# A change to a kernel

A Trainium2 kernel in raw Bass. Each change is traced through the code before it is run; then its result is given, and at the end why.

## The inputs

From the reference program:

~~~python
kernel_name = 'mk_conv_seq_d1_conv_nchw256_r4_8aa79f'
~~~

The reference program's inputs, by name, type and shape:

~~~text
x: float32 [16, 64, 16, 16]
L0_conv_norm1_g: float32 [64]
L0_conv_norm1_b: float32 [64]
L0_conv_in_w: float32 [192, 64]
L0_conv_in_b: float32 [192]
L0_conv_out_w: float32 [64, 64]
L0_conv_out_b: float32 [64]
L0_conv_proj_w: float32 [64, 64]
L0_conv_proj_b: float32 [64]
L0_conv_norm2_g: float32 [64]
L0_conv_norm2_b: float32 [64]
L0_conv_fc1_w: float32 [256, 64]
L0_conv_fc1_b: float32 [256]
L0_conv_fc2_w: float32 [64, 256]
L0_conv_fc2_b: float32 [64]
~~~

## The kernel

This version passes the check below. Parts that the changes do not touch are left out, as marked.

~~~python
from contextlib import ExitStack
import numpy as np
import concourse.bass as bass
from concourse import mybir
F32 = mybir.dt.float32
BF16 = mybir.dt.bfloat16
ALU = mybir.AluOpType
ACT = mybir.ActivationFunctionType
AX = mybir.AxisListType
B, C, HH, WW = 16, 64, 16, 16
WIN, SHIFT = 8, 4
HEADS = 8
D = C // HEADS
HIDDEN = 4 * C
EPS = 1e-6
P = 128
TOK = HH * WW
TILES = B // 2
L = WIN * WIN
BLK = TOK // P
GRP = BLK * 2
SLOTS = 4
RG = SLOTS * D
M2 = HIDDEN // P
STEP = 2 * TOK
STEPS = TILES // 2
ALL = TILES * TOK
QB = 4
VB = 5
AHEAD = 3
NV = 10
B1, BQK, QS, BV, OUTB, PROJB, B2, FC2B, FC1B = 0, 1, 2, 3, 4, 5, 6, 7, 8
E_VEC = 0
E_SEL = E_VEC + NV
E_SPREAD = E_SEL + 4
E_ONES = E_SPREAD + 8
E_SLOT = E_ONES + 2
E_ROW = E_SLOT + SLOTS
E_G1 = E_ROW + 2
E_IN = E_G1 + 2
EARLY = E_IN + 3 * C
LATE = HIDDEN + M2 * C + 2 * P + C
def swin_block_kernel(nc, x_tok_d, x_ch_d, early_d, ident_d, late_d, out_d):
    ctx = ExitStack()
    with ctx:
        def sb(name, shape, dtype=F32):
            return ctx.enter_context(nc.sbuf_tensor(name, shape, dtype))
        def bank(name, n=1):
            return ctx.enter_context(nc.psum_tensor(name, [P, n, 512], F32))
        def sem(name):
            return ctx.enter_context(nc.semaphore(name))
# ... lines 52 to 54 left out
        ident_sb = sb("ident_sb", [P, P])
        ident = ident_sb[:]
        late = sb("late", [P, LATE])
        vec = early[:, E_VEC:E_VEC + NV]
        sel4 = early[:, E_SEL:E_SEL + 4]
        spread8 = early[:, E_SPREAD:E_SPREAD + 8]
        ones2 = early[:, E_ONES:E_ONES + 2]
        slot_mask = early[:, E_SLOT:E_SLOT + SLOTS]
        row_mask = early[:, E_ROW:E_ROW + 2]
        g1 = early[:, E_G1:E_G1 + 1]
        g2 = early[:, E_G1 + 1:E_G1 + 2]
        w_in_t = early[:, E_IN:EARLY]
        w_fc1_t = late[:, 0:HIDDEN]
        w_fc2_t = late[:, HIDDEN:HIDDEN + M2 * C]
        w_v_x = late[0:C, HIDDEN + M2 * C:HIDDEN + M2 * C + P]
        out_w_x = late[0:C, HIDDEN + M2 * C + P:HIDDEN + M2 * C + 2 * P]
        proj_w_t = late[0:C, HIDDEN + M2 * C + 2 * P:LATE]
        mean_w = sb("mean_w", [P, P])
        w_scaled = sb("w_scaled", [P, 3 * C])
        w_qkv = sb("w_qkv", [P, 3 * C])
        b_qk = sb("b_qk", [P, 1])
        b_v = sb("b_v", [P, 1])
        w_out = sb("w_out", [P, 2, C])
        b_out = sb("b_out", [P, 1])
        w_fc1_s = sb("w_fc1_s", [P, HIDDEN])
        w_fc1 = sb("w_fc1", [P, HIDDEN])
        b_fc1 = sb("b_fc1", [P, M2])
        minus_sel = sb("minus_sel", [P, 4, L], BF16)
        zeros = sb("zeros", [P, P])
        stats1 = sb("stats1", [P, 2, GRP, 6])
        mv1 = sb("mv1", [P, 2, GRP, 2])
        var1 = sb("var1", [P, 2, GRP])
        rstd1 = sb("rstd1", [P, 2, GRP])
        minus_half = sb("minus_half", [P, GRP])
        xhat = sb("xhat", [P, 2, TOK])
        xn = sb("xn", [P, 2, TOK])
        qk = sb("qk", [P, QB, 2, TOK])
        masked = sb("masked", [P, QB, SLOTS, 2, TOK])
        vz = sb("vz", [P, VB, 2, BLK, HEADS, 4 * D])
        row_max = sb("row_max", [P, 2, 32])
        max_t = sb("max_t", [P, 2, 32])
        max_x = sb("max_x", [P, 2, 2, TOK], BF16)
        probs = sb("probs", [P, 2, 1024])
        sums = sb("sums", [P, 16, 32])
        recip = sb("recip", [P, 16, 2])
        attn_tok = sb("attn_tok", [P, 16, 16])
        attn = sb("attn", [P, TOK])
        y_all = sb("y_all", [P, ALL])
        y_sq = sb("y_sq", [P, TOK])
        y_part = sb("y_part", [P, TOK])
        y_mean = sb("y_mean", [P, BLK, 2])
        y_msq = sb("y_msq", [P, BLK, 2])
        y_var = sb("y_var", [P, BLK, 2])
        rstd2 = sb("rstd2", [P, BLK, 2])
        rstd2_x = sb("rstd2_x", [P, 2, BLK, P])
        z_all = sb("z_all", [P, ALL])
        hidden = sb("hidden", [P, 2, M2, 2, STEP])
        result = sb("result", [P, 2, STEP])
        ps_s = bank("ps_s", 2)
        ps_t = bank("ps_t", 2)
        ps_m = bank("ps_m", 2)
        ps_u = bank("ps_u")
        ps_o = bank("ps_o")
        early_loaded = sem("early_loaded")
        ident_loaded = sem("ident_loaded")
        late_loaded = sem("late_loaded")
        xch_loaded = sem("xch_loaded")
        zeros_set = sem("zeros_set")
        half_set = sem("half_set")
        mean_w_set = sem("mean_w_set")
        masked_zeroed = [sem(f"masked_zeroed{i}") for i in range(QB)]
        vz_zeroed = sem("vz_zeroed")
        vz_zeroed_act = sem("vz_zeroed_act")
        vz_zeroed_dve = sem("vz_zeroed_dve")
        vz_set = sem("vz_set")
        bias_product_done = sem("bias_product_done")
        b_qk_made = sem("b_qk_made")
        w_in_scaled = sem("w_in_scaled")
        w_in_mean_done = sem("w_in_mean_done")
        w_qkv_made = sem("w_qkv_made")
        minus_sel_made = sem("minus_sel_made")
        late_products_done = sem("late_products_done")
        late_weights_made = sem("late_weights_made")
        w_fc1_scaled = sem("w_fc1_scaled")
        w_fc1_mean_done = sem("w_fc1_mean_done")
        w_fc1_made = sem("w_fc1_made")
        x_stats_done = sem("x_stats_done")
        x_moments_done = sem("x_moments_done")
        x_var_done = sem("x_var_done")
        x_rstd_done = sem("x_rstd_done")
        x_scaled = sem("x_scaled")
        x_first_var_done = sem("x_first_var_done")
# ... lines 147 to 189 left out
        XTOK = [(0, 1), (1, 2), (2, 4), (4, 8)]
        def bf16_high(ap):
            return ap.bitcast(BF16).rearrange("q (i b) -> q i b", b=2)[:, :, 1]
        def xtok_load(k):
            return next(i for i, (a, b) in enumerate(XTOK) if a <= k < b)
        def tile_ok(k):
            return 0 <= k < TILES
        def tokens(k):
            return slice(k * TOK, (k + 1) * TOK)
        def score_bank(k, w):
            return ps_t if k == 0 and w == 1 else ps_s
        def scores_t_bank(k, w):
            return ps_m if k >= TILES - 3 and w == 1 else ps_t
        SPLIT = (TILES - 5, TILES - 4)
        def store_parts(s):
            return [(0, STEP // 2), (STEP // 2, STEP)] if s == STEPS - 1 else [(0, STEP)]
        def spread_bank(k):
            if k < TILES - 4:
                return ps_m[:, 1, :]
            return (ps_u[:, 0, 0:], ps_u[:, 0, TOK:], ps_o[:, 0, 0:], ps_o[:, 0, TOK:])[k - TILES + 4]
        def fc1_bank(s, m):
            return (ps_s, ps_t, ps_m)[(2 * s + m) % 3]
        def fc2_bank(s, a=0):
            return ps_o if s == 2 else ps_m if a else ps_u
        block = ctx.enter_context(nc.Block())
        @block.sync
        def _(sp):
            def mask_heads(k, dst, src, done, heads=SLOTS):
                b = k % QB
                sp.wait_ge(qk_copied, k + 1)
                if k < QB:
                    sp.wait_ge(masked_zeroed[k], 1)
                else:
                    sp.wait_ge(scores_shifted, 2 * (k - QB) + 2)
                for h in range(heads):
                    sp.dma_start(masked[dst + h:dst + C:SLOTS, b, h], qk[src + h:src + C:SLOTS, b]).then_inc(done, 16)
            for i, (a, b) in enumerate(XTOK[:2]):
                sp.dma_start(x_tok[:, a * TOK:b * TOK], x_tok_d[:, a * TOK:b * TOK]).then_inc(xtok_loaded[i], 16)
            mask_heads(0, C, 0, q_masked[0], 2)
            for k in range(1, TILES):
                mask_heads(k, 0, C, k_masked[k % QB], 2 if k in (1, 2) else SLOTS)
                mask_heads(k, C, 0, q_masked[k % QB])
            for s in range(STEPS):
# ... lines 233 to 235 left out
            for s in range(STEPS):
                sp.wait_ge(stored[s], 16 * len(store_parts(s)))
        @block.tensor
        def _(pe):
            def warm_up(products, ps=ps_t):
                for _ in range(products):
                    nc.tensor.matmul(ps[:, 0, 0:P], zeros[:], zeros[:], start=True, stop=True)
            def x_transpose(k):
                if k == 0:
                    pe.wait_ge(x_first_scaled, 1)
                    pe.wait_ge(ident_loaded, 16)
                else:
                    pe.wait_ge(x_scaled, k)
                if k >= 1:
                    pe.wait_ge(v_copied, 2 * k)
                for n in range(BLK):
                    ins = nc.tensor.transpose(ps_m[:, 0, n * P:(n + 1) * P],
                                              xhat[:, k % 2, n * P:(n + 1) * P], ident)
                ins.then_inc(x_transposed, 1)
            def project_qk(k):
                pe.wait_ge(xn_copied, k + 1)
                if k >= 2 * AHEAD + 1:
                    pe.wait_ge(z_done, k - 2 * AHEAD)
                for w in range(2):
                    r = slice(C * w, C * w + C)
                    for s in range(2):
                        ins = nc.tensor.matmul(ps_m[C * s:C * s + C, w, 0:TOK], w_qkv[r, C * s:C * s + C],
                                               xn[r, k % 2, :], start=True, stop=True, tile_position=(C * w, C * s))
                ins.then_inc(qk_projected, 1)
            def project_v(k):
                if k == 0:
                    pe.wait_ge(qk_copied, 1)
                for n in range(BLK):
                    for w in range(2):
                        r = slice(C * w, C * w + C)
                        for u in range(2):
                            t = slice((2 * n + u) * L, (2 * n + u + 1) * L)
                            ins = nc.tensor.matmul(ps_m[C * u:C * u + C, w, TOK + n * C:TOK + (n + 1) * C],
                                                   xn[r, k % 2, t], w_qkv[r, 2 * C:3 * C],
                                                   start=True, stop=True, tile_position=(C * w, C * u))
                ins.then_inc(v_projected, 1)
            def project_qkv(k):
                project_qk(k)
                project_v(k)
            def score_unit(ps, base, stationary, k, w, n, g, u):
                b = k % QB
                r = base + RG * g
                t = slice((2 * n + u) * L, (2 * n + u + 1) * L)
                o = L * (u if base else u ^ g)
                return nc.tensor.matmul(ps[o:o + L, g, n * TOK:(n + 1) * TOK], qk[r:r + RG, b, w, t],
                                        masked[r:r + RG, b, :, w, t], start=(n == 0), stop=True,
                                        skip_group_check=True, tile_position=(r, o))
            def scores_ready(k, w):
                if k == 0:
# ... lines 290 to 297 left out
            def scores_t_ready(k, w):
# ... lines 299 to 304 left out
                if k + w >= 1 and scores_t_bank(k, w) is ps_t:
                    pe.wait_ge(probs_done, 2 * k + w - (k > TILES - 3))
                if scores_t_bank(k, w) is ps_m:
                    pe.wait_ge(z_done, k - 3)
                    if k == TILES - 3:
# ... lines 310 to 312 left out
            def scores(k, w):
                scores_ready(k, w)
                for n in range(BLK):
                    for g in range(2):
                        for u in range(2):
                            ins = score_unit(score_bank(k, w), 0, qk, k, w, n, g, u)
                ins.then_inc(scores_done, 1)
            def scores_both(k, w, j, v):
                scores_ready(k, w)
                scores_t_ready(j, v)
                for n in range(BLK):
                    for g in range(2):
                        for u in range(2):
                            ins = score_unit(ps_s, 0, qk, k, w, n, g, u)
                    if n == BLK - 1:
                        ins.then_inc(scores_done, 1)
                    for g in range(2):
                        for u in range(2):
                            score_unit(scores_t_bank(j, v), C, qk, j, v, n, g, u)
            def scores_t(j, w):
                scores_t_ready(j, w)
                for n in range(BLK):
                    for g in range(2):
                        for u in range(2):
                            score_unit(scores_t_bank(j, w), C, qk, j, w, n, g, u)
            def shift_scores(k, w):
# ... lines 339 to 341 left out
                for e in range(2):
                    for g in range(2):
                        for u in range(2):
                            r = L * (u ^ g)
                            t4 = scores_t_bank(k, w)[L * u:L * u + L, g, :].rearrange("q (c e i) -> q c e i", c=8, e=2)
                            ins = nc.tensor.matmul(t4[:, :, e, :], minus_sel[r:r + L, 2 * e + g, :],
                                                   max_x[r:r + L, k % 2, w, :].rearrange("q (c i) -> q c i", c=8),
                                                   start=False, stop=True, skip_group_check=True, tile_position=(r, L * u))
                ins.then_inc(scores_shifted, 1)
            def weigh_values(k, w):
                pe.wait_ge(probs_done, 2 * k + w + 1)
                if w == 0:
                    pe.wait_ge(v_copied, 2 * k + 2)
                    if k >= 1:
                        pe.wait_ge(sums_transposed, k)
                    if k in (0, VB - 1):
                        pe.wait_ge(vz_set, 4 if k else 2)
                u5 = ps_u[:, 0, :].rearrange("q (w n e g i) -> q w n e g i", w=2, n=BLK, e=2, g=2)
                for g in range(2):
                    for n in range(BLK):
                        for h in range(SLOTS):
                            c = ((g * BLK + n) * SLOTS + h) * L
                            ins = nc.tensor.matmul(u5[32 * h:32 * h + 32, w, n, :, g, :],
                                                   vz[:, k % VB, w, n, SLOTS * g + h, :], probs[:, w, c:c + L],
                                                   start=True, stop=True, tile_position=(0, 32 * h))
                ins.then_inc(values_weighed, 1)
            def project_out(k):
                pe.wait_ge(attn_done, k + 1)
                if k == 0:
                    pe.wait_ge(late_weights_made, 6)
                    pe.wait_ge(w_fc1_made, 1)
                if k >= 1:
                    pe.wait_ge(y_var_done, k)
                for u in range(2):
                    ins = nc.tensor.matmul(ps_o[C * u:C * u + C, 0, 0:TOK], w_out[:, u, :], attn[:],
                                           start=True, stop=True, tile_position=(0, C * u))
                ins.then_inc(out_projected, 1)
            def y_sum(k):
                pe.wait_ge(y_done, k + 1)
                pe.wait_ge(y_squared, k + 1)
                for w in range(BLK):
                    for s in range(2):
                        for j in range(2):
                            c = w * P + C * j
                            src = y_sq[:, c:c + C] if s else y_all[:, k * TOK + c:k * TOK + c + C]
                            ins = nc.tensor.matmul(ps_o[C * j:C * j + C, 0, 4 * w + 2 * s:4 * w + 2 * s + 2], src, ones2,
                                                   start=True, stop=True, tile_position=(0, C * j))
                ins.then_inc(y_summed, 1)
            def y_spread(k):
# ... lines 391 to 399 left out
                elif k == TILES - 2:
                    pe.wait_ge(y_var_done, TILES)
                for n in range(BLK):
                    ins = nc.tensor.transpose(spread_bank(k)[:, n * P:(n + 1) * P], rstd2_x[:, k % 2, n, :], ident)
                ins.then_inc(y_rstd_spread, 1)
            def fc1(s, m):
# ... lines 406 to 413 left out
                for w in range(2):
                    r = slice(C * w, C * w + C)
                    ins = nc.tensor.matmul(fc1_bank(s, m)[:, w, :], w_fc1[r, m * P:(m + 1) * P],
                                           z_all[r, s * STEP:(s + 1) * STEP],
# ... lines 418 to 434 left out
            def late_products_out():
                pe.wait_ge(late_loaded, 16)
                pe.wait_ge(b_qk_made, 1)
                nc.tensor.matmul(ps_o[:, 0, 0:C], out_w_x, proj_w_t, start=True, stop=True)
                for w in range(2):
                    nc.tensor.matmul(ps_o[C * w:C * w + C, 0, C:C + 1], proj_w_t, vec[0:C, OUTB:OUTB + 1],
                                     start=True, stop=True)
            def late_products_bias():
                for m in range(M2):
                    nc.tensor.matmul(ps_o[:, 0, C + 1 + m:C + 2 + m], w_fc1_t[0:C, m * P:(m + 1) * P],
                                     vec[0:C, B2:B2 + 1], start=True, stop=True)
                nc.tensor.matmul(ps_o[:, 0, C + 3:C + 4], w_v_x, vec[0:C, B1:B1 + 1],
                                 start=True, stop=True).then_inc(late_products_done, 1)
            def fc1_mean():
                pe.wait_ge(w_fc1_scaled, 1)
                pe.wait_ge(late_weights_made, 5)
                nc.tensor.matmul(ps_o[:, 0, TOK:2 * TOK], mean_w[:], w_fc1_s[:],
                                 start=True, stop=True).then_inc(w_fc1_mean_done, 1)
            def bias_of_v():
                pe.wait_ge(late_weights_made, 5)
                for w in range(2):
                    ins = nc.tensor.matmul(ps_o[C * w:C * w + C, 0, C + 4:C + 5], w_out[:, 0, :], b_v[:],
                                           start=True, stop=True)
                ins.then_inc(late_products_done, 1)
# ... lines 459 to 470 left out
            def slot(t):
                more = tile_ok(t + 1)
                if more:
                    scores_both(t + 1, 0, t, 0)
                else:
                    scores_t(t, 0)
                if t == 1:
                    x_transpose(AHEAD + 1)
                if t >= TILES - 2:
                    y_spread(t - AHEAD - 1)
                shift_scores(t, 0)
                if t == 1:
                    weigh_values(0, 1)
                if tile_ok(t + AHEAD):
                    project_qkv(t + AHEAD)
                if t >= 2:
                    weigh_values(t - 1, 1)
                    project_out(t - 2)
                if more:
                    scores_both(t + 1, 1, t, 1)
                else:
                    scores_t(t, 1)
                shift_scores(t, 1)
                if t == 1:
                    fc1_mean()
                    bias_of_v()
                if tile_ok(t + AHEAD + 1):
                    x_transpose(t + AHEAD + 1)
                if AHEAD <= t < TILES - 3:
                    y_spread(t - AHEAD)
                weigh_values(t, 0)
                if t >= 2:
                    y_sum(t - 2)
            pe.wait_ge(zeros_set, 1)
            warm_up(8)
            pe.wait_ge(early_loaded, 16)
            nc.tensor.matmul(ps_o[:, 0, 0:1], w_in_t[0:C, 0:2 * C], vec[0:C, B1:B1 + 1],
                             start=True, stop=True).then_inc(bias_product_done, 1)
            warm_up(3)
            pe.wait_ge(mean_w_set, 1)
            pe.wait_ge(w_in_scaled, 1)
            nc.tensor.matmul(ps_u[:, 0, 0:3 * C], mean_w[:], w_scaled[:],
                             start=True, stop=True).then_inc(w_in_mean_done, 1)
            warm_up(1)
            x_transpose(0)
            warm_up(2)
            pe.wait_ge(w_qkv_made, 1)
            project_qk(0)
            late_products_out()
            warm_up(2)
            project_v(0)
            scores(0, 0)
            x_transpose(1)
            scores(0, 1)
            project_qkv(1)
            warm_up(2, ps_u)
            first_slot()
            for t in range(1, TILES):
                slot(t)
# ... lines 530 to 551 left out
        def _(dve):
            def groups(ap):
                return ap.rearrange("q (n c) -> q n c", n=GRP)
            def ln1_stats(k):
                b = k % 2
                dve.wait_ge(xtok_loaded[xtok_load(k)], 16)
                if k >= 3:
                    dve.wait_ge(x_var_done, k - 2)
                for n in range(GRP):
                    c = k * TOK + n * C
                    nc.vector.bn_stats(stats1[:, b, n, :], x_tok[:, c:c + C]).then_inc(x_stats_done, 1)
                dve.wait_ge(x_stats_done, GRP * k + GRP)
                for n in range(GRP):
                    ins = nc.vector.bn_aggr(mv1[:, b, n, :], stats1[:, b, n, :])
                ins.then_inc(x_moments_done, 1)
            def ln1_var_first():
                dve.wait_ge(x_moments_done, 1)
                nc.vector.tensor_scalar(var1[:, 0, :], mv1[:, 0, :, 1], EPS, None, op0=ALU.add).then_inc(x_first_var_done, 1)
            def ln1_scale_first():
                dve.wait_ge(x_rstd_done, 1)
                nc.vector.tensor_tensor(groups(xhat[:, 0, :]), groups(x_tok[:, tokens(0)]),
                                        rstd1[:, 0, :].unsqueeze(2).to_broadcast([P, GRP, C]),
                                        op=ALU.mult).then_inc(x_first_scaled, 1)
            def find_max(k, w):
                dve.wait_ge(scores_done, 2 * k + w + 1)
                if k >= 1:
                    dve.wait_ge(max_transposed, 2 * k + w - 1)
                nc.vector.tensor_reduce(row_max[:, w, 0:16],
                                        score_bank(k, w)[:].rearrange("q g (h j) -> q (g h) j", j=L),
                                        axis=AX.X, op=ALU.max).then_inc(max_found, 1)
            def split_max(k, w):
                dve.wait_ge(max_found, 2 * k + w + 1)
                nc.vector.tensor_tensor(row_max[:, w, 16:32], row_max[:, w, 0:16], bf16_high(row_max[:, w, 0:16]),
                                        op=ALU.subtract).then_inc(max_split, 1)
            def transpose_max(k, w):
                dve.wait_ge(max_split, 2 * k + w + 1)
                if k >= 1:
                    dve.wait_ge(max_spread, 2 * k + w - 1)
                nc.vector.transpose(max_t[:, w, :], row_max[:, w, :]).then_inc(max_transposed, 1)
            def transpose_sums(k):
                dve.wait_ge(values_weighed, 2 * k + 2)
                if k >= 1:
                    dve.wait_ge(attn_scaled, k)
                nc.vector.transpose(sums[:].rearrange("q n r -> q (n r)"), ps_u[:, 0, :]).then_inc(sums_transposed, 1)
            def invert_sums(k):
                dve.wait_ge(sums_transposed, k + 1)
                nc.vector.reciprocal(recip[:], sums[:, :, 2 * D:2 * D + 2]).then_inc(recip_done, 1)
            def scale_attn(k):
                dve.wait_ge(recip_done, k + 1)
                if k >= 1:
                    dve.wait_ge(attn_done, k)
                nc.vector.tensor_tensor(attn_tok[:].rearrange("q n (u d) -> q n u d", u=2),
                                        sums[:, :, 0:2 * D].rearrange("q n (u d) -> q n u d", u=2),
                                        recip[:].unsqueeze(3).to_broadcast([P, 16, 2, D]),
                                        op=ALU.mult).then_inc(attn_scaled, 1)
            def transpose_attn(k):
                dve.wait_ge(attn_scaled, k + 1)
                if k >= 1:
                    dve.wait_ge(out_projected, k)
                nc.vector.transpose(attn[:], attn_tok[:].rearrange("q n e -> q (n e)")).then_inc(attn_done, 1)
            def residual(k):
                dve.wait_ge(out_projected, k + 1)
                if k == 0:
                    dve.wait_ge(xch_loaded, 16)
                    dve.wait_ge(late_weights_made, 6)
                nc.vector.scalar_tensor_tensor(y_all[:, tokens(k)], ps_o[:, 0, 0:TOK], b_out[:, 0:1], x_ch[:, tokens(k)],
                                               op0=ALU.add, op1=ALU.add).then_inc(y_done, 1)
            def ln2_var(k):
                o = ps_o[:, 0, 0:8].rearrange("q (n s w) -> q n s w", n=BLK, s=2)
                dve.wait_ge(y_summed, k + 1)
                if k >= TILES - 2:
# ... lines 623 to 629 left out
                nc.vector.scalar_tensor_tensor(y_var[:], o[:, :, 1, :], EPS, y_msq[:],
                                               op0=ALU.add, op1=ALU.subtract).then_inc(y_var_done, 1)
            def ln2_scale(k):
                dve.wait_ge(y_rstd_spread, k + 2 if k in (TILES - 4, TILES - 2) else k + 1)
                nc.vector.tensor_tensor(z_all[:, tokens(k)], y_all[:, tokens(k)], spread_bank(k)[:, 0:TOK],
                                        op=ALU.mult).then_inc(z_done, 1)
            def mask_k_first(w):
                if w == 0:
                    dve.wait_ge(qk_first_copied, 1)
                else:
                    dve.wait_ge(qk_copied, 1)
                for h in range(3):
                    ins = nc.vector.tensor_scalar(masked[0:C, 0, h, w], qk[C:P, 0, w], slot_mask[C:P, h:h + 1], None,
                                                  op0=ALU.mult)
                ins.then_inc(k_masked_dve, 1)
            def late_weights():
                dve.wait_ge(late_products_done, 1)
                for u in range(2):
                    nc.vector.tensor_scalar(w_out[:, u, :], ps_o[:, 0, 0:C], row_mask[:, u:u + 1], None,
                                            op0=ALU.mult).then_inc(late_weights_made, 1)
                nc.vector.tensor_tensor(b_fc1[:], ps_o[:, 0, C + 1:C + 1 + M2], vec[:, FC1B:FC1B + M2],
                                        op=ALU.add).then_inc(late_weights_made, 1)
                nc.vector.tensor_tensor(b_out[:], ps_o[:, 0, C:C + 1], vec[:, PROJB:PROJB + 1],
                                        op=ALU.add).then_inc(late_weights_made, 1)
                nc.vector.tensor_tensor(b_v[:], ps_o[:, 0, C + 3:C + 4], vec[:, BV:BV + 1],
                                        op=ALU.add).then_inc(late_weights_made, 1)
            def late_bias():
                dve.wait_ge(late_weights_made, 5)
                dve.wait_ge(late_products_done, 2)
                nc.vector.tensor_tensor(b_out[:], b_out[:], ps_o[:, 0, C + 4:C + 5], op=ALU.add).then_inc(late_weights_made, 1)
                dve.wait_ge(w_fc1_mean_done, 1)
                dve.wait_ge(w_fc1_scaled, 1)
                nc.vector.tensor_tensor(w_fc1[:], w_fc1_s[:], ps_o[:, 0, TOK:2 * TOK],
                                        op=ALU.subtract).then_inc(w_fc1_made, 1)
            def set_ones(first, last):
                v = vz[:, first:last].rearrange("q b w n h e -> q (b w n h) e")
                for u in range(2):
                    nc.vector.memset(v[L * u:L * u + L, :, 2 * D + u:2 * D + u + 1], 1.0).then_inc(vz_set, 1)
            def spread_max_dve(k, w):
                dve.wait_ge(max_transposed, 2 * k + w + 1)
                if k >= 2:
                    dve.wait_ge(scores_shifted, 2 * (k - 2) + w + 1)
                nc.vector.tensor_tensor(max_x[:, k % 2, w, :].rearrange("q (c i) -> q c i", c=8),
                                        bf16_high(max_t[:, w, :]).unsqueeze(1).to_broadcast([P, 8, 32]),
                                        spread8.unsqueeze(2).to_broadcast([P, 8, 32]),
                                        op=ALU.mult).then_inc(max_spread, 1)
            def mask_k_half(k):
                dve.wait_ge(qk_copied, k + 1)
                dve.wait_ge(masked_zeroed[k], 1)
                for h in (2, 3):
                    ins = nc.vector.tensor_scalar(masked[0:C, k, h], qk[C:P, k], slot_mask[C:P, h:h + 1], None,
                                                  op0=ALU.mult)
                ins.then_inc(k_masked_dve, 1)
            def finish(s):
                dve.wait_ge(y_done, 2 * s + 2)
                if s >= 2:
                    dve.wait_ge(stored[s - 2], 16)
                for i, (a, b) in enumerate(store_parts(s)):
                    dve.wait_ge(fc2_done, s + 1 + i)
                    nc.vector.scalar_tensor_tensor(result[:, s % 2, a:b], fc2_bank(s, a)[:, 0, a:b], vec[:, FC2B:FC2B + 1],
                                                   y_all[:, s * STEP + a:s * STEP + b],
                                                   op0=ALU.add, op1=ALU.add).then_inc(result_done, 1)
            def slot(t):
                if tile_ok(t - AHEAD):
                    ln2_var(t - AHEAD)
                if AHEAD < t < TILES - 2:
                    ln2_scale(t - AHEAD - 1)
                if tile_ok(t + 1):
                    find_max(t + 1, 0)
                if t >= TILES - 2:
                    ln2_scale(t - AHEAD - 1)
                if t == 0:
                    mask_k_half(2)
                if t >= 1 and tile_ok(t + AHEAD + 2):
                    ln1_stats(t + AHEAD + 2)
                if tile_ok(t - 1):
                    transpose_sums(t - 1)
                if tile_ok(t + 1):
                    split_max(t + 1, 0)
                if tile_ok(t - 2) and t - 2 not in SPLIT:
                    residual(t - 2)
                if tile_ok(t + 1):
                    transpose_max(t + 1, 0)
                if tile_ok(t - 1):
                    invert_sums(t - 1)
                if tile_ok(t + 1):
                    find_max(t + 1, 1)
                if tile_ok(t - 1):
                    scale_attn(t - 1)
                if tile_ok(t + 1):
                    split_max(t + 1, 1)
                if t == 0:
                    late_weights()
                if tile_ok(t + 1):
                    transpose_max(t + 1, 1)
                if t == 0:
                    dve.wait_ge(vz_zeroed, 2)
                    set_ones(VB - 1, VB)
                if tile_ok(t - 1):
                    transpose_attn(t - 1)
                if t == 1:
                    late_bias()
            nc.vector.memset(zeros[:], 0.0).then_inc(zeros_set, 1)
            nc.vector.memset(mean_w[:], 1.0 / P).then_inc(mean_w_set, 1)
            nc.vector.memset(masked[:, 0].rearrange("q h w t -> q (h w t)"), 0.0).then_inc(masked_zeroed[0], 1)
            nc.vector.memset(vz[:, 1].rearrange("q w n h e -> q (w n h e)"), 0.0).then_inc(vz_zeroed_dve, 1)
            ln1_stats(0)
            ln1_var_first()
            dve.wait_ge(early_loaded, 16)
            nc.vector.tensor_scalar(w_scaled[:, 0:C], w_in_t[:, 0:C], g1, float(D) ** -0.5,
                                    op0=ALU.mult, op1=ALU.mult)
            nc.vector.tensor_scalar(w_scaled[:, C:3 * C], w_in_t[:, C:3 * C], g1, None,
                                    op0=ALU.mult).then_inc(w_in_scaled, 1)
            ln1_stats(1)
            ln1_scale_first()
            dve.wait_ge(w_in_mean_done, 1)
            dve.wait_ge(w_in_scaled, 1)
            nc.vector.tensor_tensor(w_qkv[:], w_scaled[:], ps_u[:, 0, 0:3 * C], op=ALU.subtract).then_inc(w_qkv_made, 1)
            dve.wait_ge(bias_product_done, 1)
            nc.vector.tensor_scalar(b_qk[:], ps_o[:, 0, 0:1], vec[:, BQK:BQK + 1], vec[:, QS:QS + 1],
                                    op0=ALU.add, op1=ALU.mult).then_inc(b_qk_made, 1)
            ln1_stats(2)
            ln1_stats(3)
            mask_k_first(0)
            mask_k_first(1)
            find_max(0, 0)
            find_max(0, 1)
            split_max(0, 0)
            transpose_max(0, 0)
            spread_max_dve(0, 0)
# ... lines 760 to 763 left out
            ln1_stats(4)
            dve.wait_ge(vz_zeroed, 1)
            dve.wait_ge(vz_zeroed_dve, 1)
            dve.wait_ge(vz_zeroed_act, 2)
            set_ones(0, VB - 1)
            ln1_stats(5)
            for t in range(TILES):
# ... lines 771 to 789 left out
        def _(act):
            def copy_xn(k):
                act.wait_ge(x_transposed, k + 1)
                if k >= 2:
                    act.wait_ge(v_projected, k - 1)
                nc.scalar.activation(xn[:, k % 2, :], ps_m[:, 0, 0:TOK], ACT.Copy).then_inc(xn_copied, 1)
            def copy_qk(k):
                act.wait_ge(v_projected, k + 1)
                if k >= QB:
                    act.wait_ge(scores_shifted, 2 * (k - QB) + 2)
                nc.scalar.activation(qk[:, k % QB], ps_m[:, :, 0:TOK], ACT.Identity,
                                     bias=b_qk[:, 0:1]).then_inc(qk_copied, 1)
            def copy_qk_first():
                act.wait_ge(qk_projected, 1)
                act.wait_ge(b_qk_made, 1)
                for w in range(2):
                    nc.scalar.activation(qk[:, 0, w], ps_m[:, w, 0:TOK], ACT.Identity,
                                         bias=b_qk[:, 0:1]).then_inc(qk_copied if w else qk_first_copied, 1)
            def copy_v(k):
                act.wait_ge(v_projected, k + 1)
                if k in (0, VB - 1):
                    act.wait_ge(vz_zeroed, 2 if k else 1)
                elif k == 1:
                    act.wait_ge(vz_zeroed_dve, 1)
                elif k < VB:
                    act.wait_ge(vz_zeroed_act, k - 1)
                if k >= VB:
                    act.wait_ge(values_weighed, 2 * (k - VB) + 2)
                for u in range(2):
                    r = slice(L * u, L * u + L)
                    nc.scalar.activation(
                        vz[r, k % VB, :, :, :, D * u:D * u + D].rearrange("q w n h d -> q w (n h) d"),
                        ps_m[r, :, TOK:TOK + P].rearrange("q w (m d) -> q w m d", d=D),
                        ACT.Copy).then_inc(v_copied, 1)
            def exponentiate(k, w):
                act.wait_ge(scores_shifted, 2 * k + w + 1)
                if k >= 1:
                    act.wait_ge(values_weighed, 2 * (k - 1) + w + 1)
                nc.scalar.activation(probs[:, w, :], scores_t_bank(k, w)[:].rearrange("q g c -> q (g c)"), ACT.Exp).then_inc(probs_done, 1)
            def bias_y(k):
                act.wait_ge(out_projected, k + 1)
                if k > SPLIT[0]:
                    act.wait_ge(y_done, k)
                nc.scalar.activation(y_part[:], ps_o[:, 0, 0:TOK], ACT.Identity, bias=b_out[:, 0:1]).then_inc(y_part_done, 1)
            def square_y(k):
                act.wait_ge(y_done, k + 1)
                if k >= 1:
                    act.wait_ge(y_summed, k)
                nc.scalar.activation(y_sq[:], y_all[:, tokens(k)], ACT.Square).then_inc(y_squared, 1)
            def mask_k_first():
                act.wait_ge(qk_copied, 1)
                act.wait_ge(masked_zeroed[0], 1)
                for w in range(2):
                    nc.scalar.activation(masked[0:C, 0, 3, w], qk[C:P, 0, w], ACT.Copy,
                                         scale=slot_mask[C:P, 3:4]).then_inc(k_masked_act, 1)
            def mask_q_first(w):
                for h in (2, 3):
                    ins = nc.scalar.activation(masked[C:P, 0, h, w], qk[0:C, 0, w], ACT.Copy, scale=slot_mask[0:C, h:h + 1])
                ins.then_inc(q_masked_act, 1)
            def square_mean(k):
                act.wait_ge(y_summed, k + 1)
                if k >= 1:
                    act.wait_ge(y_var_done, k)
                nc.scalar.activation(y_msq[:], ps_o[:, 0, 0:8].rearrange("q (n s w) -> q n s w", n=BLK, s=2)[:, :, 0, :],
                                     ACT.Square).then_inc(y_msq_done, 1)
            def gelu(s, m):
                act.wait_ge(fc1_done, 2 * s + m + 1)
                if s == 0 and m == 0:
                    act.wait_ge(late_weights_made, 3)
                if s >= 2:
                    act.wait_ge(fc2_done, s - 1)
                nc.scalar.activation(hidden[:, s % 2, m], fc1_bank(s, m)[:], ACT.Gelu,
                                     bias=b_fc1[:, m:m + 1]).then_inc(gelu_done, 1)
            def slot(t):
                exponentiate(t, 0)
                if tile_ok(t + AHEAD):
                    copy_qk(t + AHEAD)
                    copy_v(t + AHEAD)
                if t - 2 in SPLIT:
                    bias_y(t - 2)
                if tile_ok(t - 2):
                    square_y(t - 2)
                exponentiate(t, 1)
                if tile_ok(t + AHEAD + 1):
                    copy_xn(t + AHEAD + 1)
                if tile_ok(t - 2):
                    square_mean(t - 2)
            act.dma_start(early[:], early_d).then_inc(early_loaded, 16)
            act.dma_start(ident_sb[:], ident_d).then_inc(ident_loaded, 16)
            for i, (a, b) in enumerate(XTOK[2:], 2):
                act.dma_start(x_tok[:, a * TOK:b * TOK], x_tok_d[:, a * TOK:b * TOK]).then_inc(xtok_loaded[i], 16)
                if i == 2:
                    act.dma_start(late[:], late_d).then_inc(late_loaded, 16)
            act.dma_start(x_ch[:], x_ch_d).then_inc(xch_loaded, 16)
            act.wait_ge(early_loaded, 16)
            nc.scalar.activation(minus_sel[:], sel4.unsqueeze(2).to_broadcast([P, 4, L]), ACT.Copy).then_inc(minus_sel_made, 1)
            act.wait_ge(zeros_set, 1)
            for b in (2, 3):
                nc.scalar.activation(vz[:, b].rearrange("q w n h e -> q (w n h e)"), zeros[:, 0:1].to_broadcast([P, 1024]),
                                     ACT.Copy).then_inc(vz_zeroed_act, 1)
            copy_xn(0)
            copy_qk_first()
            mask_k_first()
            copy_v(0)
            mask_q_first(0)
            copy_xn(1)
            mask_q_first(1)
            copy_qk(1)
            copy_v(1)
            act.wait_ge(late_loaded, 16)
            nc.scalar.activation(w_fc1_s[:], w_fc1_t, ACT.Copy, scale=g2).then_inc(w_fc1_scaled, 1)
            copy_xn(2)
            exponentiate(0, 0)
            copy_qk(2)
# ... lines 904 to 917 left out
            for s in range(2, STEPS):
                for m in range(M2):
                    gelu(s, m)
        @block.gpsimd
        def _(pool):
            def groups(ap):
                return ap.rearrange("q (n c) -> q n c", n=GRP)
            def ln1_rstd(k):
                b = k % 2
                if k == 0:
                    pool.wait_ge(x_first_var_done, 1)
                else:
                    pool.wait_ge(x_moments_done, k + 1)
                    nc.gpsimd.tensor_scalar(var1[:, b, :], mv1[:, b, :, 1], 1.0, EPS,
                                            op0=ALU.mult, op1=ALU.add).then_inc(x_var_done, 1)
                    pool.wait_ge(x_var_done, k)
                nc.gpsimd.tensor_tensor(rstd1[:, b, :], var1[:, b, :], minus_half[:], op=ALU.pow).then_inc(x_rstd_done, 1)
            def ln1_scale(k):
                b = k % 2
                pool.wait_ge(x_rstd_done, k + 1)
                if k >= 2:
                    pool.wait_ge(x_transposed, k - 1)
                nc.gpsimd.tensor_tensor(groups(xhat[:, b, :]), groups(x_tok[:, tokens(k)]),
                                        rstd1[:, b, :].unsqueeze(2).to_broadcast([P, GRP, C]),
                                        op=ALU.mult).then_inc(x_scaled, 1)
            def spread_max(k, w):
                pool.wait_ge(max_transposed, 2 * k + w + 1)
                if k >= 2:
                    pool.wait_ge(scores_shifted, 2 * (k - 2) + w + 1)
                nc.gpsimd.tensor_tensor(max_x[:, k % 2, w, :].rearrange("q (c i) -> q c i", c=8),
                                        bf16_high(max_t[:, w, :]).unsqueeze(1).to_broadcast([P, 8, 32]),
                                        spread8.unsqueeze(2).to_broadcast([P, 8, 32]),
                                        op=ALU.mult).then_inc(max_spread, 1)
            def ln2_rstd(k):
                pool.wait_ge(y_var_done, k + 1)
                if k >= 1:
                    pool.wait_ge(y_rstd_wide, k)
                nc.gpsimd.tensor_tensor(rstd2[:].rearrange("q n w -> q (n w)"), y_var[:].rearrange("q n w -> q (n w)"),
                                        minus_half[:], op=ALU.pow).then_inc(y_rstd_done, 1)
            def ln2_widen(k):
                pool.wait_ge(y_rstd_done, k + 1)
                if k >= 2:
                    pool.wait_ge(y_rstd_spread, k - 1)
                nc.gpsimd.tensor_scalar(rstd2_x[:, k % 2].rearrange("q w (u c) -> q w u c", u=2),
                                        rstd2[:].unsqueeze(3).to_broadcast([P, BLK, 2, C]), 1.0, None,
                                        op0=ALU.mult).then_inc(y_rstd_wide, 1)
            def residual(k):
                pool.wait_ge(y_part_done, k - SPLIT[0] + 1)
                nc.gpsimd.tensor_tensor(y_all[:, tokens(k)], y_part[:], x_ch[:, tokens(k)], op=ALU.add).then_inc(y_done, 1)
            def zero_values(b):
                nc.gpsimd.memset(vz[:, b].rearrange("q w n h e -> q (w n h e)"), 0.0).then_inc(vz_zeroed, 1)
            def slot(t):
                if t >= 1:
                    spread_max(t, 1)
                if tile_ok(t - AHEAD):
                    ln2_rstd(t - AHEAD)
                    ln2_widen(t - AHEAD)
                if tile_ok(t + 1):
                    spread_max(t + 1, 0)
                if tile_ok(t + AHEAD + 2):
                    ln1_rstd(t + AHEAD + 2)
                    ln1_scale(t + AHEAD + 2)
                if t - 2 in SPLIT:
                    residual(t - 2)
            def zero_masked(b):
                nc.gpsimd.memset(masked[:, b].rearrange("q h w t -> q (h w t)"), 0.0).then_inc(masked_zeroed[b], 1)
            nc.gpsimd.memset(minus_half[:], -0.5).then_inc(half_set, 1)
            zero_masked(1)
            zero_masked(2)
            zero_values(0)
            pool.wait_ge(half_set, 1)
            ln1_rstd(0)
            ln1_rstd(1)
            ln1_scale(1)
            pool.wait_ge(early_loaded, 16)
            ln1_rstd(2)
            ln1_scale(2)
            pool.wait_ge(max_found, 1)
            zero_masked(3)
            ln1_rstd(3)
            ln1_scale(3)
            zero_values(VB - 1)
            ln1_rstd(4)
            ln1_scale(4)
# ... lines 1002 to 1006 left out
def kernel(**inputs):
# ... lines 1008 to 1014 left out
    q = np.arange(P)
    ident = np.eye(P, dtype=f)
    row_ch = (q // D // 2 % 2 * SLOTS + q // 32) * D + q % D
    qk_ch = (q % C // 32 * SLOTS + q % SLOTS) * D + q % 32 // SLOTS
    slot_mask = np.zeros((P, SLOTS), f)
    slot_mask[q, q % SLOTS] = 1
    in_w = np.concatenate([a["in_w"][qk_ch[:C]], a["in_w"][C + qk_ch[:C]], a["in_w"][2 * C:]], 0)
    sel4 = np.zeros((P, 4), f)
    sel4[q, q // 32 % 2 * 2 + q % 16 // 8] = -1
    spread8 = np.zeros((P, 8), f)
    spread8[q, q % 8] = 1
    ones2 = np.zeros((P, 2), f)
    ones2[q, q // C] = 1.0 / C
    row_mask = np.zeros((P, 2), f)
    row_mask[q, q // D % 2] = 1
    def twice(v):
        return np.concatenate([v, v], 0)
# ... lines 1032 to 1044 left out
    for name, v in (("x_tok_d", x_tok), ("x_ch_d", x_ch), ("early_d", early), ("ident_d", ident), ("late_d", late)):
        arrays[name] = np.ascontiguousarray(v)
        args.append(nc.dram_tensor(name, v.shape, mybir.dt.from_np(v.dtype), kind="ExternalInput").ap())
    args.append(nc.dram_tensor("out_d", (P, ALL), F32, kind="ExternalOutput").ap())
# ... lines 1049 to 1054 left out
~~~

## The check

Each version is built for the chip and then run in the instruction-level simulator with its race detector on. The run must end, and the outputs must be finite and agree with the reference within bounds. A version can fail by a data race, a semaphore race, a deadlock, NaN or inf, wrong values, a read of memory that it has not written, or a refusal by the build. The simulator fills memory that was never written with NaN and refuses most reads of bytes that still belong to an earlier tile.

## Change 1, to the kernel above

~~~diff
--- before.py
+++ after.py
@@ -71,7 +71,9 @@
         proj_w_t = late[0:C, HIDDEN + M2 * C + 2 * P:LATE]
         mean_w = sb("mean_w", [P, P])
         w_scaled = sb("w_scaled", [P, 3 * C])
-        w_qkv = sb("w_qkv", [P, 3 * C])
+        w_qk = sb("w_qk", [P, 2 * C])
+        centre = sb("centre", [P, P])
+        w_v = sb("w_v", [P, P])
         b_qk = sb("b_qk", [P, 1])
         b_v = sb("b_v", [P, 1])
         w_out = sb("w_out", [P, 2, C])
@@ -90,7 +92,7 @@
         xn = sb("xn", [P, 2, TOK])
         qk = sb("qk", [P, QB, 2, TOK])
         masked = sb("masked", [P, QB, SLOTS, 2, TOK])
-        vz = sb("vz", [P, VB, 2, BLK, HEADS, 4 * D])
+        vz = sb("vz", [P, VB, BLK, 2, HEADS, 4 * D])
         row_max = sb("row_max", [P, 2, 32])
         max_t = sb("max_t", [P, 2, 32])
         max_x = sb("max_x", [P, 2, 2, TOK], BF16)
@@ -131,7 +133,11 @@
         b_qk_made = sem("b_qk_made")
         w_in_scaled = sem("w_in_scaled")
         w_in_mean_done = sem("w_in_mean_done")
-        w_qkv_made = sem("w_qkv_made")
+        w_qk_made = sem("w_qk_made")
+        centre_made = sem("centre_made")
+        w_v_zeroed = sem("w_v_zeroed")
+        w_v_centred = sem("w_v_centred")
+        w_v_made = sem("w_v_made")
         minus_sel_made = sem("minus_sel_made")
         late_products_done = sem("late_products_done")
         late_weights_made = sem("late_weights_made")
@@ -259,20 +265,18 @@
                 for w in range(2):
                     r = slice(C * w, C * w + C)
                     for s in range(2):
-                        ins = nc.tensor.matmul(ps_m[C * s:C * s + C, w, 0:TOK], w_qkv[r, C * s:C * s + C],
+                        ins = nc.tensor.matmul(ps_m[C * s:C * s + C, w, 0:TOK], w_qk[r, C * s:C * s + C],
                                                xn[r, k % 2, :], start=True, stop=True, tile_position=(C * w, C * s))
                 ins.then_inc(qk_projected, 1)
             def project_v(k):
                 if k == 0:
                     pe.wait_ge(qk_copied, 1)
+                    pe.wait_ge(w_v_made, 2)
                 for n in range(BLK):
-                    for w in range(2):
-                        r = slice(C * w, C * w + C)
-                        for u in range(2):
-                            t = slice((2 * n + u) * L, (2 * n + u + 1) * L)
-                            ins = nc.tensor.matmul(ps_m[C * u:C * u + C, w, TOK + n * C:TOK + (n + 1) * C],
-                                                   xn[r, k % 2, t], w_qkv[r, 2 * C:3 * C],
-                                                   start=True, stop=True, tile_position=(C * w, C * u))
+                    for u in range(2):
+                        t = slice((2 * n + u) * L, (2 * n + u + 1) * L)
+                        ins = nc.tensor.matmul(ps_m[C * u:C * u + C, n, TOK:TOK + P], xn[:, k % 2, t], w_v[:],
+                                               start=True, stop=True, tile_position=(0, C * u))
                 ins.then_inc(v_projected, 1)
             def project_qkv(k):
                 project_qk(k)
@@ -362,7 +366,7 @@
                         for h in range(SLOTS):
                             c = ((g * BLK + n) * SLOTS + h) * L
                             ins = nc.tensor.matmul(u5[32 * h:32 * h + 32, w, n, :, g, :],
-                                                   vz[:, k % VB, w, n, SLOTS * g + h, :], probs[:, w, c:c + L],
+                                                   vz[:, k % VB, n, w, SLOTS * g + h, :], probs[:, w, c:c + L],
                                                    start=True, stop=True, tile_position=(0, 32 * h))
                 ins.then_inc(values_weighed, 1)
             def project_out(k):
@@ -509,12 +513,15 @@
             warm_up(3)
             pe.wait_ge(mean_w_set, 1)
             pe.wait_ge(w_in_scaled, 1)
-            nc.tensor.matmul(ps_u[:, 0, 0:3 * C], mean_w[:], w_scaled[:],
+            nc.tensor.matmul(ps_u[:, 0, 0:2 * C], mean_w[:], w_scaled[:, 0:2 * C],
                              start=True, stop=True).then_inc(w_in_mean_done, 1)
+            pe.wait_ge(centre_made, 1)
+            nc.tensor.matmul(ps_u[:, 0, 2 * C:3 * C], centre[:], w_scaled[:, 2 * C:3 * C],
+                             start=True, stop=True).then_inc(w_v_centred, 1)
             warm_up(1)
             x_transpose(0)
             warm_up(2)
-            pe.wait_ge(w_qkv_made, 1)
+            pe.wait_ge(w_qk_made, 1)
             project_qk(0)
             late_products_out()
             warm_up(2)
@@ -662,7 +669,7 @@
                 nc.vector.tensor_tensor(w_fc1[:], w_fc1_s[:], ps_o[:, 0, TOK:2 * TOK],
                                         op=ALU.subtract).then_inc(w_fc1_made, 1)
             def set_ones(first, last):
-                v = vz[:, first:last].rearrange("q b w n h e -> q (b w n h) e")
+                v = vz[:, first:last].rearrange("q b n w h e -> q (b n w h) e")
                 for u in range(2):
                     nc.vector.memset(v[L * u:L * u + L, :, 2 * D + u:2 * D + u + 1], 1.0).then_inc(vz_set, 1)
             def spread_max_dve(k, w):
@@ -732,7 +739,7 @@
             nc.vector.memset(zeros[:], 0.0).then_inc(zeros_set, 1)
             nc.vector.memset(mean_w[:], 1.0 / P).then_inc(mean_w_set, 1)
             nc.vector.memset(masked[:, 0].rearrange("q h w t -> q (h w t)"), 0.0).then_inc(masked_zeroed[0], 1)
-            nc.vector.memset(vz[:, 1].rearrange("q w n h e -> q (w n h e)"), 0.0).then_inc(vz_zeroed_dve, 1)
+            nc.vector.memset(vz[:, 1].rearrange("q n w h e -> q (n w h e)"), 0.0).then_inc(vz_zeroed_dve, 1)
             ln1_stats(0)
             ln1_var_first()
             dve.wait_ge(early_loaded, 16)
@@ -740,11 +747,13 @@
                                     op0=ALU.mult, op1=ALU.mult)
             nc.vector.tensor_scalar(w_scaled[:, C:3 * C], w_in_t[:, C:3 * C], g1, None,
                                     op0=ALU.mult).then_inc(w_in_scaled, 1)
+            dve.wait_ge(ident_loaded, 16)
+            nc.vector.tensor_scalar(centre[:], ident, 1.0 / P, None, op0=ALU.subtract).then_inc(centre_made, 1)
             ln1_stats(1)
             ln1_scale_first()
             dve.wait_ge(w_in_mean_done, 1)
             dve.wait_ge(w_in_scaled, 1)
-            nc.vector.tensor_tensor(w_qkv[:], w_scaled[:], ps_u[:, 0, 0:3 * C], op=ALU.subtract).then_inc(w_qkv_made, 1)
+            nc.vector.tensor_tensor(w_qk[:], w_scaled[:, 0:2 * C], ps_u[:, 0, 0:2 * C], op=ALU.subtract).then_inc(w_qk_made, 1)
             dve.wait_ge(bias_product_done, 1)
             nc.vector.tensor_scalar(b_qk[:], ps_o[:, 0, 0:1], vec[:, BQK:BQK + 1], vec[:, QS:QS + 1],
                                     op0=ALU.add, op1=ALU.mult).then_inc(b_qk_made, 1)
@@ -799,6 +808,12 @@
                     act.wait_ge(scores_shifted, 2 * (k - QB) + 2)
                 nc.scalar.activation(qk[:, k % QB], ps_m[:, :, 0:TOK], ACT.Identity,
                                      bias=b_qk[:, 0:1]).then_inc(qk_copied, 1)
+            def make_w_v():
+                act.wait_ge(w_v_centred, 1)
+                act.wait_ge(w_v_zeroed, 1)
+                for w in range(2):
+                    r = slice(C * w, C * w + C)
+                    nc.scalar.activation(w_v[r, r], ps_u[r, 0, 2 * C:3 * C], ACT.Copy).then_inc(w_v_made, 1)
             def copy_qk_first():
                 act.wait_ge(qk_projected, 1)
                 act.wait_ge(b_qk_made, 1)
@@ -818,8 +833,8 @@
                 for u in range(2):
                     r = slice(L * u, L * u + L)
                     nc.scalar.activation(
-                        vz[r, k % VB, :, :, :, D * u:D * u + D].rearrange("q w n h d -> q w (n h) d"),
-                        ps_m[r, :, TOK:TOK + P].rearrange("q w (m d) -> q w m d", d=D),
+                        vz[r, k % VB, :, :, :, D * u:D * u + D].rearrange("q n w h d -> q n (w h) d"),
+                        ps_m[r, :, TOK:TOK + P].rearrange("q n (m d) -> q n m d", d=D),
                         ACT.Copy).then_inc(v_copied, 1)
             def exponentiate(k, w):
                 act.wait_ge(scores_shifted, 2 * k + w + 1)
@@ -885,9 +900,10 @@
             nc.scalar.activation(minus_sel[:], sel4.unsqueeze(2).to_broadcast([P, 4, L]), ACT.Copy).then_inc(minus_sel_made, 1)
             act.wait_ge(zeros_set, 1)
             for b in (2, 3):
-                nc.scalar.activation(vz[:, b].rearrange("q w n h e -> q (w n h e)"), zeros[:, 0:1].to_broadcast([P, 1024]),
+                nc.scalar.activation(vz[:, b].rearrange("q n w h e -> q (n w h e)"), zeros[:, 0:1].to_broadcast([P, 1024]),
                                      ACT.Copy).then_inc(vz_zeroed_act, 1)
             copy_xn(0)
+            make_w_v()
             copy_qk_first()
             mask_k_first()
             copy_v(0)
@@ -965,7 +981,7 @@
                 pool.wait_ge(y_part_done, k - SPLIT[0] + 1)
                 nc.gpsimd.tensor_tensor(y_all[:, tokens(k)], y_part[:], x_ch[:, tokens(k)], op=ALU.add).then_inc(y_done, 1)
             def zero_values(b):
-                nc.gpsimd.memset(vz[:, b].rearrange("q w n h e -> q (w n h e)"), 0.0).then_inc(vz_zeroed, 1)
+                nc.gpsimd.memset(vz[:, b].rearrange("q n w h e -> q (n w h e)"), 0.0).then_inc(vz_zeroed, 1)
             def slot(t):
                 if t >= 1:
                     spread_max(t, 1)
@@ -985,6 +1001,7 @@
             zero_masked(1)
             zero_masked(2)
             zero_values(0)
+            nc.gpsimd.memset(w_v[:], 0.0).then_inc(w_v_zeroed, 1)
             pool.wait_ge(half_set, 1)
             ln1_rstd(0)
             ln1_rstd(1)
~~~

### Trace

**Step 1. The hunks in order.**
- Buffers: `w_qkv` [P,192] goes. `w_qk` [P,128], `centre` [P,128] and `w_v` [P,128] come. `vz` swaps its `w` dim (of size 2) and its block dim to [P,VB,BLK,2,HEADS,32].
- Semaphores: `w_qkv_made` becomes `w_qk_made`. `centre_made`, `w_v_zeroed`, `w_v_centred`, `w_v_made` are new.
- PE `project_qk` reads `w_qk`. `project_v` becomes four K=128 products into `ps_m[C*u.., n, TOK:TOK+P]`, with a wait on `w_v_made` 2 at k=0.
- PE `weigh_values` indexes `vz[..., n, w, ...]`.
- PE prologue: the `mean_w` product shrinks to `ps_u` columns 0:128. A `centre` product writes `ps_u` columns 128:192.
- DVE: `set_ones` and memset names change, a `centre` build is added, and the weight subtract is narrowed to 0:128.
- ACT: `make_w_v` is added after `copy_xn(0)`, `copy_v` is re-indexed, and the zeroing names change.
- Pool: a memset of `w_v` is added, and `zero_values` names change.

**Step 2. Space and names.** Per partition, 192 floats go and 384 come, so growth is 768 bytes. Both bf and fp32 products keep fp32 operands. No printed line still reads `w_qkv`. This closes by arithmetic and by the renamed reads in `project_qk` and `project_v`.

**Step 3. Arithmetic of the centring.** `centre = ident - 1/128`, which is symmetric. `centre.T @ w_scaled[:, 128:192]` gives w minus the mean over 128 rows, the same value as the earlier `w_scaled - mean_w.T @ w_scaled`. `ident` comes from `np.eye(P)`, and the DVE waits `ident_loaded` 16 before reading it. Values agree.

**Step 4. Is `w_v` fully written before its first read?** Pool memsets all 128x128, incrementing `w_v_zeroed` to 1. ACT waits for that, then writes `w_v[0:64,0:64]` and `w_v[64:128,64:128]` from `ps_u[r,0,128:192]`, 64 columns each, with two increments. PE waits `w_v_made` 2. The off-diagonal zeros are ordered through ACT's wait. Input and output partitions match. Closed by `pe.wait_ge(w_v_made, 2)`.

**Step 5. The V layout.** For n=0, u=1, t=64:128, the stationary is `xn[:, 0, 64:128]` (K=128, M=64) and the moving operand is `w_v` (N=128). Output goes to partitions 64:128, bank 0, columns 256:384. Columns 0:64 of that come from `xn` partitions 0:64 (`w` = 0) and 64:128 from partitions 64:128 (`w` = 1), because `w_v` is block diagonal. For n=1 the bank is 1. `copy_v` reads both banks as q n (16) d and writes `vz` as q n (w h) d. With strides 256 for w and 32 for h, the merge of (w h) is uniform at 32. At k=5 the slot is 0 and the same shapes hold; at k=7 it is slot 2. `weigh_values` picks n, w, SLOTS*g+h. The layouts agree. The K=128 tiles sit at (0,0) and (0,64), which are column tiles, and these write different partitions of one bank, which the Trainium skill's PSUM page allows.

**Step 6. Is `ps_m` still kept apart by bank?** `project_v(0)` waits `qk_copied` 1, after both `copy_qk_first` reads, and `copy_qk(k)` waits `v_projected` k+1. `x_transpose(k)` waits `v_copied` 2k. Moving the V output from bank w to bank n touches the same two banks, so these waits still cover it.

**Step 7. Can the prologue deadlock?** DVE builds `centre` after `ident_loaded`, an ACT-queue DMA with no predecessor wait. PE waits `w_in_scaled`, then `centre_made`, both produced before DVE waits on `w_in_mean_done`. ACT's `make_w_v` needs the centred product, issued by PE before `x_transpose(0)`, and the pool memset, issued before any wait on that queue. PE's wait for `w_v_made` comes later. No cycle.

**Step 8. Who touches bank `ps_u` in the prologue?** Three accesses matter:
- PE: `matmul(ps_u[:, 0, 0:2 * C], ...)` increments `w_in_mean_done`. Then, after `pe.wait_ge(centre_made, 1)`, comes `matmul(ps_u[:, 0, 2 * C:3 * C], ...)`, which increments `w_v_centred`.
- DVE: after `dve.wait_ge(w_in_mean_done, 1)` and `dve.wait_ge(w_in_scaled, 1)`, it reads `ps_u[:, 0, 0:2 * C]`.
- ACT: after `w_v_centred`, it reads `ps_u[r, 0, 2 * C:3 * C]`.

Question: is the second PE write ordered with the DVE read? The DVE read waits for `w_in_mean_done`, which the first product alone raises. Nothing on DVE waits for `w_v_centred`. The second product waits for `centre_made`, raised earlier on DVE than the read, and does not wait for `w_qk_made`; that wait comes only before `project_qk(0)`. The other DVE waits in between, `xtok_loaded`, `x_stats_done` and `x_rstd_done`, come from DMA, DVE and Pool, with no path from PE. So write and read are unordered, in one 2 KiB bank and on all four quadrants.

**Step 9. Do disjoint columns excuse it?** The Trainium skill's PSUM page says a TensorE write and a VectorE read in one bank and quadrant collide even at disjoint columns, and that guarding must be per bank and quadrant. The kernel keeps this elsewhere: `fc1_mean` writes `ps_o` columns 256:512 yet waits `late_weights_made` 5 for DVE reads of columns below 68, and `project_out(0)` waits `w_fc1_made` though its output is 0:256. Step 8 stays open as a bank conflict.

**Step 10. ACT against DVE on the same bank.** `make_w_v` follows `copy_xn(0)`, which waits `x_transposed` 1, which follows `x_first_scaled`. DVE issues the `w_qk` subtract just after `ln1_scale_first`, while ACT never waits `w_qk_made`. ACT's read and DVE's read of `ps_u` are also unordered. The page counts two reads as a collision too.

**Step 11. Remaining uses of `ps_u`.** `warm_up(2, ps_u)` comes after `project_v(0)`, hence after `w_v_made` 2, and after the `w_qk_made` wait. That overwrite is ordered. The left-out lines of `first_slot` and the others come later in PE order and cannot order the prologue pair.

**Step 12. Weighing.** Values, layout, zeroing and progress all hold. What remains is the split `ps_u` product: the PE write to columns 128:192 against the DVE read of columns 0:128, with no ordering wait on any schedule. The second, weaker conflict is ACT's read against DVE's read. The first is met earliest, before any output exists. The residual doubt is only whether these accesses are judged by bank or by bytes. The forecast is a data race by PSUM bank conflict in the prologue.

Verdict before the run: it fails with a data race (chance of passing: 14 in 100).

### Result

The version failed with a data race.

~~~text
PsumBankConflict: PSUM bank conflict (core 0): DVE READ(ps_u) and the earlier PE WRITE(ps_u) both use PSUM bank 6, partitions 0-31, and nothing orders them: the earlier instruction is PE instruction #14 and engine DVE is only synchronized with PE instructions through #13.
Prior Instruction I-172 :  PE Matmult wait:S[centre_made]>=1 out=[dt.float32@ps_u_set+128:[[512, 128], [1, 64]]] in=[dt.float32@w_scaled_set+128:[[192, 128], [1, 64]], dt.float32@centre_set:[[128, 128], [1, 128]]] start_tensor_calc=True stop_tensor_calc=True tile_size=(128, 128) tile_position=(0, 0)  update:S[w_v_centred]++1
Current Instruction I-1288 : DVE TensorTensor wait:S[w_in_scaled]>=1 out=[dt.float32@w_qk_set:[[128, 128], [1, 128]]] in=[dt.float32@w_scaled_set:[[192, 128], [1, 128]], dt.float32@ps_u_set:[[512, 128], [1, 128]]] op=AluOpType.subtract  update:S[w_qk_made]++1
~~~

## Trying a fix

Step 8 found this: PE #14 (I-172) writes `ps_u` columns 128:192, while DVE's `w_qk` subtract (I-1288) is synchronized only through #13, raising `w_in_mean_done`. DVE must wait `w_v_centred`. Step 10's ACT read in `make_w_v` needs `w_qk_made` too; both columns can then keep bank 6.

~~~diff
--- before.py
+++ after.py
@@ -753,4 +753,5 @@
             ln1_scale_first()
             dve.wait_ge(w_in_mean_done, 1)
+            dve.wait_ge(w_v_centred, 1)
             dve.wait_ge(w_in_scaled, 1)
             nc.vector.tensor_tensor(w_qk[:], w_scaled[:, 0:2 * C], ps_u[:, 0, 0:2 * C], op=ALU.subtract).then_inc(w_qk_made, 1)
@@ -811,4 +812,5 @@
             def make_w_v():
                 act.wait_ge(w_v_centred, 1)
+                act.wait_ge(w_qk_made, 1)
                 act.wait_ge(w_v_zeroed, 1)
                 for w in range(2):
~~~

Bank 6 is now used in the order PE products, DVE subtract, ACT copies; `w_v_made` 2 precedes the `warm_up(2, ps_u)` overwrite. The new waits close no cycle: PE's second product needs only `centre_made`, raised earlier on DVE, and the subtract needs nothing from ACT. Both semaphores rise to 1 once. The remaining risk is a later fault that the stop hid, in the new V layout or in left-out lines; the layout was recounted and agrees, so a pass is likely. Chance of passing: 90 in 100.

The patched version passed the check.

The run confirms that the patched version passes; it was not run on a chip. The patch cures the fault, giving up overlap of the centred product and ACT's copies with the subtract. The `w_qk_made` wait was not tested alone. "DVE must wait" is too strong: the product could wait for `w_qk_made`. "needs nothing from ACT" is false: ACT issues the `early_loaded` and `ident_loaded` DMAs, before `make_w_v`. "needs only `centre_made`" omits `mean_w_set` and `w_in_scaled`, raised earlier.

## Why change 1 failed

The deciding rule, from the message and the Trainium skill's PSUM page, goes by bank and partition quadrant, so disjoint columns do not excuse an unordered write and read. In the starting kernel one product wrote all of `0:3 * C`, and `w_in_mean_done` covered that whole write before the only reader ran.

A chip can be harmed too: the page gives a collision error with wrong data read when such accesses overlap. Whether these overlap on a chip was not run.

The trace in hindsight. The forecast was right. Step 8 decided it, and step 9 supplied the bank rule; both hold. One side remark is false: step 2 says that "Both bf and fp32 products keep fp32 operands", but the products in `shift_scores` read `minus_sel` and `max_x`, which are BF16. The changed products do have fp32 operands, so the forecast is not touched. The result settles the doubt in step 12 whether the accesses "are judged by bank or by bytes": the message names bank 6 although the columns are disjoint. Step 10's second conflict, ACT's read of `ps_u` against DVE's read, is not in the message. The code shows no order between those reads in the failing version, and the patched version orders them by ACT's wait for `w_qk_made`, so no run tested that pair unordered by itself. Step 11 mentions left-out lines but does not rest on them.

To carry over. When one PSUM product is split into two with separate semaphores, check that every access by another engine to that bank, on a partition quadrant that the later write touches, is ordered with that write, before or after it, even if the columns are disjoint.
